# Expert-slot tail with remainders formed on TensorE and ScalarE, and the final layer norm interleaved with the row gathers

A Trainium2 kernel in raw Bass, reviewed for correctness before it was run.

## The reference

~~~python
import numpy as np
import jax
import jax.numpy as jnp
def _softmax(x, axis=-1):
    return jax.nn.softmax(x, axis=axis)
def _gelu(x):
    return jax.nn.gelu(x, approximate=True)
def _silu(x):
    return jax.nn.silu(x)
def _sigmoid(x):
    return jax.nn.sigmoid(x)
def _layernorm(x, axis=-1, eps=1e-05):
    m = jnp.mean(x, axis=axis, keepdims=True)
    v = jnp.var(x, axis=axis, keepdims=True)
    return (x - m) / jnp.sqrt(v + eps)
def _scatter_add(tgt, idx, src, axis=0):
    return tgt.at[idx].add(src)
def _segment_sum(src, seg, n):
    return jax.ops.segment_sum(src, seg, n)
kernel_name = 'mk_seq_postln_d1_jaxref_r4_d1227e'
def setup_inputs(seed: int=0):
    np.random.seed(seed)
    _w = jnp.asarray
    def _L0_attn_setup():
        import jax, jax.numpy as jnp
        import numpy as np
        import math
        N_HEAD = 16
        N_EMBD = 512
        HEAD_DIM = 128
        N_LAYER = 24
        EPS = 1e-05
        def _get_alibi_slopes(n_heads):
            def pow2(n):
                start = 2 ** (-2 ** (-(math.log2(n) - 3)))
                return [start * start ** i for i in range(n)]
            if math.log2(n_heads).is_integer():
                return pow2(n_heads)
            c = 2 ** math.floor(math.log2(n_heads))
            s = pow2(c)
            extra = _get_alibi_slopes(2 * c)
            return s + extra[0::2][:n_heads - c]
        ALIBI_SLOPES = jnp.asarray(np.array(_get_alibi_slopes(N_HEAD), dtype=np.float32))
        def rmsnorm(x, w, eps=EPS):
            xf = x.astype(jnp.float32)
            out = xf * jax.lax.rsqrt(jnp.mean(xf * xf, axis=-1, keepdims=True) + eps)
            return (out * w.astype(jnp.float32)).astype(x.dtype)
        key = jax.random.key(seed)
        ks = jax.random.split(key, 8)
        B, T, C, H, D = (2, 512, N_EMBD, N_HEAD, HEAD_DIM)
        sc = 1.0 / math.sqrt(C)
        proj_std = 0.5 / math.sqrt(C) / math.sqrt(N_LAYER)
        return {'x': jax.random.normal(ks[0], (B, T, C), jnp.float32), 'Wq': jax.random.normal(ks[1], (C, H * D), jnp.float32) * sc, 'Wk': jax.random.normal(ks[2], (C, H * D), jnp.float32) * sc, 'Wv': jax.random.normal(ks[3], (C, H * D), jnp.float32) * sc, 'Wproj': jax.random.normal(ks[4], (H * D, C), jnp.float32) * proj_std, 'q_rms_w': jnp.ones((D,), jnp.float32), 'k_rms_w': jnp.ones((D,), jnp.float32), 'subln_w': jnp.ones((D,), jnp.float32)}
    _L0_attn_in = _L0_attn_setup()
    def _L0_ffn_setup():
        import jax, jax.numpy as jnp
        import numpy as np
        NUM_EXPERTS = 8
        TOP_K = 2
        key = jax.random.key(seed)
        k1, k2, k3, k4 = jax.random.split(key, 4)
        B, T, C, E, D = (4, 512, 512, NUM_EXPERTS, 512)
        scale = 0.02
        return {'x': jax.random.normal(k1, (B, T, C), dtype=jnp.float32), 'w_router': jax.random.normal(k2, (C, E), dtype=jnp.float32) * scale, 'w_fc': jax.random.normal(k3, (E, C, D), dtype=jnp.float32) * scale, 'w_proj': jax.random.normal(k4, (E, D, C), dtype=jnp.float32) * scale}
    _L0_ffn_in = _L0_ffn_setup()
    _d = {'L0_attn_x': _L0_attn_in['x'], 'L0_attn_Wq': _L0_attn_in['Wq'], 'L0_attn_Wk': _L0_attn_in['Wk'], 'L0_attn_Wv': _L0_attn_in['Wv'], 'L0_attn_Wproj': _L0_attn_in['Wproj'], 'L0_attn_q_rms_w': _L0_attn_in['q_rms_w'], 'L0_attn_k_rms_w': _L0_attn_in['k_rms_w'], 'L0_attn_subln_w': _L0_attn_in['subln_w'], 'L0_ffn_w_router': _L0_ffn_in['w_router'], 'L0_ffn_w_fc': _L0_ffn_in['w_fc'], 'L0_ffn_w_proj': _L0_ffn_in['w_proj']}
    _x0 = _d['L0_attn_x']
    _d['L0_attn_x'] = jax.random.normal(jax.random.fold_in(jax.random.key(seed), 1), (4, 512, 512), dtype=_x0.dtype)
    del _x0
    return _d
def reference(L0_attn_x, L0_attn_Wq, L0_attn_Wk, L0_attn_Wv, L0_attn_Wproj, L0_attn_q_rms_w, L0_attn_k_rms_w, L0_attn_subln_w, L0_ffn_w_router, L0_ffn_w_fc, L0_ffn_w_proj):
    def _L0_attn_ref(x, Wq, Wk, Wv, Wproj, q_rms_w, k_rms_w, subln_w):
        import jax, jax.numpy as jnp
        import numpy as np
        import math
        N_HEAD = 16
        N_EMBD = 512
        HEAD_DIM = 128
        N_LAYER = 24
        EPS = 1e-05
        def _get_alibi_slopes(n_heads):
            def pow2(n):
                start = 2 ** (-2 ** (-(math.log2(n) - 3)))
                return [start * start ** i for i in range(n)]
            if math.log2(n_heads).is_integer():
                return pow2(n_heads)
            c = 2 ** math.floor(math.log2(n_heads))
            s = pow2(c)
            extra = _get_alibi_slopes(2 * c)
            return s + extra[0::2][:n_heads - c]
        ALIBI_SLOPES = jnp.asarray(np.array(_get_alibi_slopes(N_HEAD), dtype=np.float32))
        def rmsnorm(x, w, eps=EPS):
            xf = x.astype(jnp.float32)
            out = xf * jax.lax.rsqrt(jnp.mean(xf * xf, axis=-1, keepdims=True) + eps)
            return (out * w.astype(jnp.float32)).astype(x.dtype)
        B, T, C = x.shape
        H, D = (N_HEAD, HEAD_DIM)
        q = (x @ Wq).reshape(B, T, H, D)
        k = (x @ Wk).reshape(B, T, H, D)
        v = (x @ Wv).reshape(B, T, H, D)
        q = rmsnorm(q, q_rms_w)
        k = rmsnorm(k, k_rms_w)
        idx = jnp.arange(T)
        dist = jnp.maximum(idx[:, None] - idx[None, :], 0).astype(jnp.float32)
        bias = -dist[None, :, :] * ALIBI_SLOPES[:, None, None]
        causal = idx[:, None] >= idx[None, :]
        scale = 1.0 / math.sqrt(D)
        scores = jnp.einsum('bthd,bshd->bhts', q, k) * scale + bias[None]
        scores = jnp.where(causal[None, None], scores, -jnp.inf)
        attn = jax.nn.softmax(scores, axis=-1)
        y = jnp.einsum('bhts,bshd->bhtd', attn, v)
        y = rmsnorm(y, subln_w)
        y = y.transpose(0, 2, 1, 3).reshape(B, T, H * D)
        return y @ Wproj
    def _L0_ffn_ref(x, w_router, w_fc, w_proj):
        import jax, jax.numpy as jnp
        import numpy as np
        NUM_EXPERTS = 8
        TOP_K = 2
        B, T, C = x.shape
        E = w_fc.shape[0]
        x_flat = x.reshape(-1, C)
        N = x_flat.shape[0]
        router_logits = x_flat @ w_router
        top_vals, top_idx = jax.lax.top_k(router_logits, TOP_K)
        probs = jax.nn.softmax(top_vals, axis=-1)
        rows = jnp.arange(N)[:, None]
        w_tok = jnp.zeros((N, E), dtype=x.dtype).at[rows, top_idx].add(probs)
        h = jnp.einsum('nc,ecd->ned', x_flat, w_fc)
        h = jnp.square(jax.nn.relu(h))
        y = jnp.einsum('ned,edc->nec', h, w_proj)
        out = jnp.einsum('nec,ne->nc', y, w_tok)
        return out.reshape(B, T, C)
    x = L0_attn_x
    x = _layernorm(x + _L0_attn_ref(x, L0_attn_Wq, L0_attn_Wk, L0_attn_Wv, L0_attn_Wproj, L0_attn_q_rms_w, L0_attn_k_rms_w, L0_attn_subln_w), axis=-1)
    x = _layernorm(x + _L0_ffn_ref(x, L0_ffn_w_router, L0_ffn_w_fc, L0_ffn_w_proj), axis=-1)
    return x
_drawn_inputs = setup_inputs
def setup_inputs(seed=0):
    import zlib
    import numpy as np
    out = dict(_drawn_inputs(seed))
    spreads = {'L0_attn_q_rms_w': (1.0, 0.2),
     'L0_attn_k_rms_w': (1.0, 0.2),
     'L0_attn_subln_w': (1.0, 0.2)}
    factors = {}
    for name, (base, spread) in spreads.items():
        noise = np.random.default_rng([zlib.crc32(name.encode()), seed]).standard_normal(out[name].shape)
        drawn = base * np.exp(spread * noise) if base else spread * noise
        out[name] = jnp.asarray(drawn.astype(out[name].dtype))
    for name, factor in factors.items():
        out[name] = (out[name] * factor).astype(out[name].dtype)
    return out
~~~

## The kernel before

This version passed the check below.

Parts that the change does not touch are left out, as marked.

~~~python
from contextlib import ExitStack
import numpy as np
import concourse.bass as bass
from concourse import mybir
dt = mybir.dt
F32, F32R = dt.float32, dt.float32r
ALU = mybir.AluOpType
ACT = mybir.ActivationFunctionType
AX = mybir.AxisListType
P = 128
B, T, C = 4, 512, 512
H, D = 16, 128
EPS = 1e-5
NT = B * T // P
TB = T // P
CT = C // P
HG = 4
NHG = H // HG
GW = HG * D
MASKED = 1e30
GROUP_SLOPE = 2.0 ** (-HG / 2)
E = 8
F = 512
FT = F // P
SLOT_TILES = 2 * NT + E - 1
REGION_TILES = NT + 1
SPARE_TILE = E * REGION_TILES
CLEAR_STEPS = NT - 3
CLEARED = SLOT_TILES // CLEAR_STEPS
EARLY_PADS = 3
WHOLE = 2.0 ** 23
HALF_TILE = (P - 1) / (2.0 * P)
WB = 24
RAW = 8
W_ROUNDS = NHG * CT
YB = 4
# ... lines 37 to 44 left out
def attention_phase(nc, sem, x_t, w_all, qk_w, consts, y_scratch, ident, w_raw, w_hi, w_lo, early_loaded, subln_d, subln, yn):
# ... lines 46 to 48 left out
    with ctx:
        def sb(name, shape, dtype=F32):
            return ctx.enter_context(nc.sbuf_tensor(name, shape, dtype))
# ... lines 52 to 80 left out
        def ps(name):
            return ctx.enter_context(nc.psum_tensor(name, [P, GW], F32))
# ... lines 83 to 111 left out
        FIRST = ((1, 0), (0, CT), (2, 0))
        last_it = its - 1
        @block.sync
        def _(sp):
# ... lines 116 to 119 left out
            for m, at in FIRST[0:2]:
# ... lines 121 to 123 left out
                else:
                    sp.dma_start(w_raw[:, at:at + CT, :], first[m]).then_inc(w_first[m], 16)
            sp.dma_start(ident[:, :], ident_d).then_inc(const_loaded, 16)
            sp.dma_start(qkw[:, :], qk_w).then_inc(const_loaded, 16)
            sp.dma_start(dist[:, :], dist_d).then_inc(const_loaded, 16)
# ... lines 129 to 131 left out
            sp.wait_ge(w_ready, CT)
            sp.dma_start(w_raw[:, 0:CT, :], first[2]).then_inc(w_first[2], 16)
            for n in (2, 3):
                sp.wait_ge(x_ready, n - 1)
# ... lines 136 to 158 left out
        def _(act):
            def square(out, src, projected, count, done):
                if projected is not None:
                    act.wait_ge(projected, count)
                nc.scalar.activation(out[:, :, 0:D], src[:, :].rearrange("p (h d) -> p h d", h=HG), ACT.Square,
                                     scale=float(D) ** -0.5).then_inc(done, 1)
            def round_x(parity, loaded):
                act.wait_ge(x_loaded[parity], loaded)
                nc.scalar.activation(x_hi[:, parity, :], x_raw[:, parity, :], ACT.Copy).then_inc(x_rounded, 1)
            def round_k(parity, i, count):
                act.wait_ge(k_turned, count)
                nc.scalar.activation(
                    kt_hi[:, bass.ds(parity, 1), :, i * P:(i + 1) * P].rearrange("p a h t -> p (a h) t"),
                    kt_ps[:, :].rearrange("p (h t) -> p h t", h=HG), ACT.Copy).then_inc(k_rounded, 1)
            def round_q(i, count):
                act.wait_ge(q_turned, count)
                out = qt_first if i == 0 else qt_hi[:, :, :]
                nc.scalar.activation(out, qt_ps[:, :].rearrange("p (h t) -> p h t", h=HG),
                                     ACT.Copy, scale=q_scale[:, 0:1]).then_inc(q_rounded, 1)
            def keep_v(parity, i, count):
                act.wait_ge(v_projected, count)
# ... lines 180 to 190 left out
            for sq in (ksq, qsq):
                nc.scalar.activation(sq[:, :, D], half[:, :], ACT.Copy, scale=-2 * EPS).then_inc(set_up, 1)
            round_x(0, 16)
            round_first(*FIRST[0])
# ... lines 195 to 206 left out
            def body(it, last):
                for i in range(TB):
# ... lines 209 to 232 left out
                    if i < 3:
                        act.wait_ge(w_loaded, it * 16 + 16)
                        nc.scalar.activation(
                            one(w_hi[:, bass.ds(w_block((it // CT + 1) % 2, i, it % CT), 1), :]),
                            one(w_raw[:, bass.ds(raw_block(it, i), 1), :]), ACT.Copy).then_inc(w_rounded, 1)
                    softmax(2)
                    if ahead:
# ... lines 240 to 276 left out
        def _(dve):
            def heads(ap):
                return ap.rearrange("p (h d) -> p h d", h=HG)
            def row_means(sq, ms, squared, count, done):
                dve.wait_ge(squared, count)
                nc.vector.tensor_reduce(ms, sq[:, :, :], AX.X, ALU.add).then_inc(done, 1)
            def normalise(out, src, r, ready, count, done):
                dve.wait_ge(ready, count)
                nc.vector.tensor_tensor(heads(out), heads(src[:, :]),
                                        r.unsqueeze(2).to_broadcast([P, HG, D]), ALU.mult).then_inc(done, 1)
            def split_x(parity, count):
                dve.wait_ge(x_rounded, count)
                nc.vector.tensor_tensor(x_lo[:, parity, :], x_raw[:, parity, :], x_hi[:, parity, :],
                                        ALU.subtract).then_inc(x_ready, 1)
            def split_q(i, count):
                dve.wait_ge(q_rounded, count)
                if i == 0:
                    dve.nop(nofuse=True).then_inc(q_ready, 1)
                    return
                nc.vector.scalar_tensor_tensor(qt_lo[:, :, :].rearrange("p h t -> p (h t)"), qt_ps[:, :], q_scale[:, 0:1],
# ... lines 297 to 310 left out
            def split_first(s, m, at):
                for c in range(CT):
                    dve.wait_ge(w_rounded, s * CT + c + 1)
                    blk = w_block(0, m, c)
                    nc.vector.tensor_tensor(w_lo[:, blk, :], w_raw[:, at + c, :], w_hi[:, blk, :],
                                            ALU.subtract).then_inc(w_ready, 1)
            split_x(0, 1)
            split_first(0, *FIRST[0])
            split_first(1, *FIRST[1])
            dve.wait_ge(const_loaded, 64)
            nc.vector.tensor_tensor(q_scale[:, :], qkw[:, 0:1], qkw[:, 1:2], ALU.mult).then_inc(scale_set, 1)
            dve.wait_ge(scale_set, 1)
            nc.vector.tensor_scalar(q_scale[:, :], q_scale[:, :], -float(D) ** -0.5, None, ALU.mult)\
# ... lines 324 to 347 left out
            def body(hg, b, last):
                it = hg * B + b
                for i in range(TB):
# ... lines 351 to 383 left out
                    if i < 3:
                        dve.wait_ge(w_rounded, it * 3 + 3 * CT + i + 1)
                        blk = w_block((hg + 1) % 2, i, b)
                        nc.vector.tensor_tensor(
                            one(w_lo[:, bass.ds(blk, 1), :]), one(w_raw[:, bass.ds(raw_block(it, i), 1), :]),
                            one(w_hi[:, bass.ds(blk, 1), :]), ALU.subtract).then_inc(w_ready, 1)
            set_biases()
            with dve.Fori(0, NHG - 1) as hg:
# ... lines 392 to 401 left out
        def _(pe):
            def project(out, m, x_buf, parity, first=0, last=3 * CT):
                for s in range(first, last):
                    c, part = divmod(s, 3)
# ... lines 406 to 408 left out
                return mm
            def turn(out, src, done):
                for h in range(HG):
                    mm = nc.tensor.transpose(out[:, h * P:(h + 1) * P], src[:, h * D:(h + 1) * D], ident[:, :])
                mm.then_inc(done, 1)
            pe.wait_ge(set_up, 5)
            pe.wait_ge(x_ready, 1)
            for s, ((m, _), out, done) in enumerate(zip(FIRST, (k_ps, q_ps, v_ps),
# ... lines 417 to 423 left out
                for c in range(CT):
                    pe.wait_ge(w_ready, s * CT + c + 1)
                    mm = project(out, m, 0, 0, 3 * c, 3 * c + 3)
                mm.then_inc(done, 1)
            def body(it, last):
                for i in range(TB):
# ... lines 430 to 435 left out
                    def score(h):
                        if i == 0:
                            nc.tensor.matmul(score_ps[:, 0:width], qt_first[:, h, :], kt_first[:, h, :],
                                             start=True, stop=True).then_inc(scored, 1)
                            return
                        for part in range(3):
# ... lines 442 to 497 left out
    def wait_for_y(engine):
        engine.wait_ge(y_stored[0], 16 * (its * TB // 2 + 2))
        engine.wait_ge(y_stored[1], 16 * (its * TB // 2 + 1))
    return wait_for_y
def token_steps(engine, step):
    for s in (0, 1):
# ... lines 504 to 507 left out
    for s in (NT - 2, NT - 1):
        step(s, s % 2, s // 2)
def s_between(s, first, last):
    return first <= s <= last if isinstance(s, int) else first <= 2 and last >= NT - 3
def before_step(s, limit):
    return isinstance(s, int) and s < limit
def mixture_phase(nc, sem, y_scratch, w_last, subln, early_loaded, wait_for_y, x_d, w_router, route_consts, w_experts,
# ... lines 515 to 518 left out
    with ctx:
        def sb(name, shape, dtype=F32):
            return ctx.enter_context(nc.sbuf_tensor(name, shape, dtype))
# ... lines 522 to 563 left out
        def ps(name):
            return ctx.enter_context(nc.psum_tensor(name, [P, C], F32))
# ... lines 566 to 591 left out
        LAST = NHG - 1
        def tile_of(tiles, t):
            return tiles[t] if isinstance(t, int) else rows_of(tiles[bass.ds(t, 1), :, :])
        def route_sync(sp):
            def load_y(t, b):
                src = y_tiles[t] if isinstance(t, int) else \
                    y_tiles[bass.ds(t, 1), :, :, :].rearrange("o p g c -> (o p) g c")
                sp.dma_start(y_raw[:, b, :, :], src).then_inc(y_loaded[b], 16)
            def load_x(t, b):
                sp.dma_start(x_nat[:, b, :], tile_of(x_tiles, t)).then_inc(x_loaded[b], 16)
# ... lines 602 to 607 left out
            for dst, src in zip((before, experts, run, floors, tiles), route_consts):
                sp.dma_start(dst[:, :], src).then_inc(const_loaded, 16)
            def step(s, b, h):
                if not before_step(s, 1) and not (isinstance(s, int) and s >= NT - 2):
# ... lines 612 to 630 left out
        def route_scalar(act):
# ... lines 632 to 635 left out
            def keep_x1(t, b):
                act.wait_ge(x1_turned, t + 1)
                nc.scalar.activation(x1_t[:, :], x1_ps[:, :], ACT.Copy).then_inc(x1_t_ready, 1)
                out = x1[:, t, :] if isinstance(t, int) else one(x1[:, bass.ds(t, 1), :])
                nc.scalar.activation(out, x1_now[:, b, :], ACT.Copy).then_inc(x1_kept, 1)
            def second_weight(t, b):
                act.wait_ge(gap_ready, t + 1)
                act.wait_ge(gates_ready, t + 1)
                src = gap[:, t:t + 1] if isinstance(t, int) else gap[:, bass.ds(t, 1)]
                nc.scalar.activation(second[:, b:b + 1], src, ACT.Exp).then_inc(second_ready, 1)
            act.wait_ge(early_loaded, 32)
            for g in range(NHG):
# ... lines 648 to 664 left out
        def route_gpsimd(pool):
            def load_expert(m):
                part = slice(expert_block(0) + m * CT, expert_block(0) + (m + 1) * CT)
                src = w_experts[0, :, m * CT * F:(m + 1) * CT * F].rearrange("p (c f) -> p c f", c=CT)
                pool.dma_start(w_hi[:, part, :], src).then_inc(we_loaded[m], 16)
                pool.dma_start(w_raw[:, (1 - m) * CT:(2 - m) * CT, :], src).then_inc(we_loaded[m], 16)
            def split_expert(m):
                pool.wait_ge(we_loaded[m], 32)
                for c in range(CT):
                    blk = expert_block(0) + m * CT + c
                    nc.gpsimd.tensor_tensor(w_lo[:, blk, :], w_raw[:, (1 - m) * CT + c, :], w_hi[:, blk, :],
                                            ALU.subtract).then_inc(we_split, 1)
            pool.wait_ge(y_turned, NHG)
            load_expert(0)
# ... lines 679 to 685 left out
            def dispatch(t, b):
                pool.wait_ge(slots_ready, t + 1)
                pool.nop(nofuse=True)
                for j in range(2):
                    pool.indirect_dma_start(slots_x, bass.IndirectOffsetOnAxis(ap=slot_now[:, b, j:j + 1], axis=0),
                                            x1_now[:, b, :], None).then_inc(dispatched[b], 16)
            def send_gates(t, b):
                pool.wait_ge(gates_ready, t + 3)
                pool.nop(nofuse=True)
                for j in range(2):
                    pool.indirect_dma_start(slots_g, bass.IndirectOffsetOnAxis(ap=slot_now[:, b, j:j + 1], axis=0),
                                            gate_now[:, b, j:j + 1], None).then_inc(gates_sent[b], 16)
            def step(s, b, h):
                if not before_step(s, 1):
# ... lines 700 to 718 left out
        def route_vector(dve):
            def split_y(g, count):
                dve.wait_ge(yt_rounded, count)
                nc.vector.scalar_tensor_tensor(yt_lo[:, g, :], turn_ps[g][:, :], subln[:, 0:1],
                                               yt_hi[:, g, :], ALU.mult, ALU.subtract).then_inc(yt_ready, 1)
            def add_residual(t, b, loaded):
                dve.wait_ge(projected, t + 1)
# ... lines 726 to 732 left out
            def layernorm(t, b, sent):
# ... lines 734 to 739 left out
                nc.vector.tensor_scalar(x1_now[:, b, :], res[:, :], mean_var[:, 0:1], rstd[:, 0:1],
                                        ALU.subtract, ALU.mult).then_inc(x1_ready, 1)
            def choose(t):
                dve.wait_ge(routed, t + 1)
# ... lines 744 to 750 left out
                out = gap[:, t:t + 1] if isinstance(t, int) else gap[:, bass.ds(t, 1)]
                nc.vector.tensor_tensor(out, best[:, 1:2], best[:, 0:1], ALU.subtract).then_inc(gap_ready, 1)
                dve.wait_ge(best_placed, t + 1)
                nc.vector.tensor_copy(choice[:, :], best_at[:, 0:2]).then_inc(chosen, 1)
# ... lines 755 to 760 left out
            def gates(t, b):
                dve.wait_ge(second_ready, t + 1)
                nc.vector.tensor_scalar(either[:, :], second[:, b:b + 1], 1.0, None, ALU.add).then_inc(either_ready, 1)
                dve.wait_ge(either_ready, t + 1)
                nc.vector.reciprocal(gate_now[:, b, 0:1], either[:, :]).then_inc(first_share, 1)
# ... lines 766 to 787 left out
            def slot_tables():
# ... lines 789 to 813 left out
                then(nc.vector.tensor_copy(bases[:, :], floors[:, :].rearrange("p (e t) -> p e t", e=E)[:, :, 0]))
            dve.nop(nofuse=True).then_inc(gates_ready, 2)
            nc.vector.memset(half[:, :], -0.5).then_inc(set_up, 1)
            nc.vector.memset(eps[:, :], EPS).then_inc(set_up, 1)
# ... lines 818 to 823 left out
            for h in range(HG):
                dve.wait_ge(wp_rounded, h + 1)
                blk = proj_block(LAST * HG + h)
                nc.vector.tensor_tensor(w_lo[:, blk, :], w_raw[:, h, :], w_hi[:, blk, :],
                                        ALU.subtract).then_inc(wp_ready, 1)
            def step(s, b, h):
                turning = not (isinstance(s, int) and s == NT - 1)
                if isinstance(s, int) and s == 1:
                    dve.wait_ge(const_loaded, 96)
                    dve.nop(nofuse=True).then_inc(run_ready, 1)
                    nc.vector.tensor_copy(before_b[:, :], before[:, :]).then_inc(set_up, 1)
                if not before_step(s, 1):
# ... lines 836 to 860 left out
        def route_tensor(pe):
            def turn_y(src, g):
                for h in range(HG):
                    mm = nc.tensor.transpose(turn_ps[g][:, h * P:(h + 1) * P],
# ... lines 865 to 885 left out
            def rank(t):
                pe.wait_ge(both_ready, t + 1)
                nc.tensor.matmul(rank_ps, before_b[:, :], both[:, :], start=True, stop=True)
                nc.tensor.matmul(total_ps, ones_b[:, :], both[:, :], start=True, stop=True).then_inc(ranked, 1)
            pe.wait_ge(early_loaded, 32)
            for g in range(NHG):
# ... lines 892 to 907 left out
                        if g == 2:
                            if before_step(s, 2):
                                pe.wait_ge(const_loaded, 96)
                                pe.wait_ge(set_up, 6)
                            route(s - 1)
                        if g == 3:
                            rank(s - 1)
            token_steps(pe, step)
            turn_x1(NT - 1, 1)
            route(NT - 1)
            rank(NT - 1)
        WT = CT + FT
        gs = sb("gs", [P, YB])
        beyond = sb("beyond", [P, 2 * NT, E - 1])
        shrink = sb("shrink", [P, E - 1])
        shift = sb("shift", [P, 2 * NT])
        place_y = sb("place_y", [P, 2 * NT])
        slot_y = sb("slot_y", [P, 2, NT], dt.uint32)
        due_f = sb("due_f", [P, NT, 2])
        due = sb("due", [P, 2, NT], dt.int32)
        xs, hid, yo = y_raw[:, 0, 0:2, :], y_raw[:, 0, 2:4, :], y_raw[:, 1, :, :]
        xt_hi, ht_hi = yt_hi[:, 0:2, :], yt_hi[:, 2:4, :]
        xt_lo, ht_lo = yt_lo[:, 0:2, :], yt_lo[:, 2:4, :]
        relu = x_nat[:, 0, :]
        end_stats = sb("stats3", [P, NT, 6])
        end_mean_var = sb("mean_var3", [P, NT, 2])
        end_var = sb("var_eps3", [P, NT])
        RB, GB = 4, 8
        END_BATCHES = ((0, 4), (4, 8), (8, 12), (12, 14), (14, 16))
        end_half = sb("half3", [P, RB])
        end_rstd = sb("rstd3", [P, NT])
        minus_mean = sb("minus_mean", [P, NT])
        xt_ps, h_ps = turn_ps[0:2], turn_ps[2:4]
        ht_ps, ye_ps = [out_ps[0], x1_ps], [out_ps[1], router_ps]
        end_set_up = sem("e_set_up")
        table_done = sem("slot_step")
        slots_known = sem("slots_known")
        g_loaded = [sem(f"g_loaded{y}") for y in range(YB)]
        we_cast = sem("we_loaded")
        xs_loaded = [sem("xs_loaded0"), sem("xs_loaded1")]
        xs_turned, xt_rounded, xt_ready = sem("xs_turned"), sem("xt_rounded"), sem("xt_ready")
        up_done, relu_done, hid_ready = sem("up_done"), sem("relu_done"), sem("hid_ready")
        hid_turned, ht_rounded, ht_ready = sem("hid_turned"), sem("ht_rounded"), sem("ht_ready")
        down_done, yo_ready = sem("down_done"), sem("yo_ready")
        yo_stored = [sem(f"yo_stored{y}") for y in range(YB)]
        second_gathered = [sem(f"second_gathered{t}") for t in range(GB)]
        first_gathered, end_stats_done = [sem("first_gathered0"), sem("first_gathered1")], sem("e_stats_done")
        end_var_ready, end_var_biased, end_rstd_ready = sem("e_var_ready"), sem("e_var_biased"), sem("e_rstd_ready")
        mean_ready, fin_ready = sem("mean_ready"), sem("fin_ready")
        fin_stored = sem("fin_stored")
        g_slots = slots_g.rearrange("(k p) c -> k p c", p=P)
        y_slot = slots_y.rearrange("(k p) c -> k p c", p=P)
        out_tiles = out_d.rearrange("(t p) c -> t p c", p=P)
        LOOPED = (SLOT_TILES - 4) // YB
        def slot_steps(engine, slot_step):
            with engine.Fori(0, LOOPED) as quad:
                for y in range(YB):
                    slot_step(quad * YB + y, y % 2, quad * 2 + y // 2, y, quad)
            for k in range(YB * LOOPED, SLOT_TILES):
                slot_step(k, k % 2, k // 2, k % YB, k // YB)
        def more(k, ahead):
            return (k if isinstance(k, int) else YB * LOOPED - 1) + ahead < SLOT_TILES
        def slots_sync(sp):
            for y in range(YB):
                sp.nop(nofuse=True).then_inc(yo_stored[y], 16)
            def tile_at(k):
                return sp.value_load(from_tile[0:1, k:k + 1] if isinstance(k, int) else from_tile[0:1, bass.ds(k, 1)],
                                     min_val=0, max_val=SPARE_TILE)
            def load_rows(at, b):
                sp.dma_start(xs[:, b, :], rows_of(x_slots[bass.ds(at, 1), :, :])).then_inc(xs_loaded[b], 16)
            def load_gates(at, y):
                sp.dma_start(gs[:, y:y + 1], rows_of(g_slots[bass.ds(at, 1), :, :])).then_inc(g_loaded[y], 16)
            for b in range(2):
                sp.wait_ge(dispatched[b], 32 * (NT // 2))
            sp.wait_ge(tables_known, 1)
            for k in range(4):
                if k < EARLY_PADS:
                    sp.wait_ge(padded[k], 16)
                else:
# ... lines 987 to 1013 left out
            for t in range(NT):
                sp.wait_ge(fin_ready, t + 1)
                sp.dma_start(out_tiles[t], x1[:, t, :]).then_inc(fin_stored, 16)
            sp.wait_ge(fin_stored, 16 * NT)
        def slots_gpsimd(pool):
            def load_and_split(e, end):
                blk = expert_block(e)
                src = w_experts[e] if isinstance(e, int) else rows_of(w_experts[bass.ds(e, 1), :, :])
                if not (isinstance(e, int) and e == 1):
                    pool.dma_start(w_raw[:, :, :].rearrange("p s f -> p (s f)"), src).then_inc(raw_loaded, 16)
                pool.wait_ge(raw_loaded, 16 * e)
                if end is not None:
                    pool.wait_ge(down_done, end)
                    pool.nop(nofuse=True)
                hi = w_hi[:, blk:blk + WT, :] if isinstance(e, int) else w_hi[:, bass.ds(blk, WT), :]
                pool.dma_start(hi.rearrange("p s f -> p (s f)"), src).then_inc(we_cast, 16)
                pool.wait_ge(we_cast, 16 * e)
                for s in range(WT):
                    hi, lo = (w[:, blk + s, :] if isinstance(e, int) else one(w[:, bass.ds(blk + s, 1), :])
                              for w in (w_hi, w_lo))
                    nc.gpsimd.tensor_tensor(lo, w_raw[:, s, :], hi, ALU.subtract).then_inc(we_split, 1)
                pool.wait_ge(we_split, WT * e + WT)
            for b in range(2):
# ... lines 1037 to 1040 left out
            with pool.Fori(3, E) as e:
                end = pool.value_load(end_i[0:1, bass.ds(e - 3, 1)], min_val=1, max_val=SLOT_TILES)
                load_and_split(e, end)
            def rows_stored(j, t):
                end = pool.value_load(due[0:1, j, t:t + 1], min_val=1, max_val=SLOT_TILES)
                for y in range(YB):
                    pool.wait_ge(yo_stored[y], (end + (YB - 1 - y)) // YB * 16 + 16)
                pool.nop(nofuse=True)
            def gather(t, j, done):
                pool.indirect_dma_start(x1[:, t, :], None, slots_y,
                                        bass.IndirectOffsetOnAxis(ap=slot_y[:, j, t:t + 1], axis=0),
                                        compute_op=ALU.add).then_inc(done, 16)
            def end_inverse_std(first, last):
                pool.wait_ge(end_var_biased, last)
                nc.gpsimd.tensor_tensor(end_rstd[:, first:last], end_var[:, first:last], end_half[:, 0:last - first],
                                        ALU.pow).then_inc(end_rstd_ready, last - first)
            pool.wait_ge(slots_known, 2)
            pool.wait_ge(x1_kept, NT)
            for t in range(NT):
                if t % 2 == 0:
                    rows_stored(0, t + 1)
                gather(t, 0, first_gathered[t // GB])
            for t in range(NT):
                if t % 2 == 0:
                    rows_stored(1, t + 1)
                if t % GB == 0:
                    pool.wait_ge(first_gathered[t // GB], 16 * GB)
                if t >= GB:
                    pool.wait_ge(second_gathered[t - GB], 16)
                gather(t, 1, second_gathered[t % GB])
            pool.wait_ge(end_set_up, 1)
            for first, last in END_BATCHES:
                end_inverse_std(first, last)
        def slots_scalar(act):
            act.nop(nofuse=True).then_inc(hid_ready, 1)
            def round_x(b, count):
                act.wait_ge(xs_turned, count)
                nc.scalar.activation(xt_hi[:, b, :], xt_ps[b][:, :], ACT.Copy).then_inc(xt_rounded, 1)
            def rectify(b, k):
                act.wait_ge(up_done, k + 1)
                act.wait_ge(hid_ready, k + 1)
                nc.scalar.activation(relu[:, :], h_ps[b][:, :], ACT.Relu).then_inc(relu_done, 1)
            round_x(0, 1)
            rectify(0, 0)
            round_x(1, 2)
            def slot_step(k, b, h, y, q):
                act.wait_ge(hid_turned, k + 1)
                nc.scalar.activation(ht_hi[:, b, :], ht_ps[b][:, :], ACT.Copy).then_inc(ht_rounded, 1)
                if more(k, 1):
                    rectify(1 - b, k + 1)
                if more(k, 2):
                    round_x(b, k + 3)
                act.wait_ge(down_done, k + 1)
                act.wait_ge(yo_stored[y], q * 16 + 16)
                act.wait_ge(g_loaded[y], q * 16 + 16)
                nc.scalar.activation(yo[:, y, :], ye_ps[b][:, :], ACT.Copy, scale=gs[:, y:y + 1]).then_inc(yo_ready, 1)
            slot_steps(act, slot_step)
            for t in range(NT):
                act.wait_ge(mean_ready, t + 1)
                nc.scalar.activation(x1[:, t, :], x1[:, t, :], ACT.Identity, scale=end_rstd[:, t:t + 1],
                                     bias=minus_mean[:, t:t + 1]).then_inc(fin_ready, 1)
        def slots_vector(dve):
            steps = [0]
            def then(op):
                steps[0] += 1
                op.then_inc(table_done, 1)
                dve.wait_ge(table_done, steps[0])
            nc.vector.memset(end_half[:, :], -0.5).then_inc(end_set_up, 1)
            all_slots = slot[:, :, :].rearrange("p t j -> p (t j)")
            then(nc.vector.tensor_tensor(beyond[:, :, :], all_slots.unsqueeze(2).to_broadcast([P, 2 * NT, E - 1]),
                                         bases[:, 1:E].unsqueeze(1)
                                         .to_broadcast([P, 2 * NT, E - 1]), ALU.is_gt))
            then(nc.vector.tensor_scalar(shrink[:, :], n_tiles[:, 0:E - 1], -float(REGION_TILES), float(P),
                                         ALU.add, ALU.mult))
            then(nc.vector.tensor_tensor(beyond[:, :, :], beyond[:, :, :],
                                         shrink[:, :].unsqueeze(1).to_broadcast([P, 2 * NT, E - 1]), ALU.mult))
            then(nc.vector.tensor_reduce(shift[:, :], beyond[:, :, :], AX.X, ALU.add))
            then(nc.vector.tensor_tensor(place_y[:, :], all_slots, shift[:, :], ALU.add))
            by_rank = place_y[:, :].rearrange("p (t j) -> p t j", j=2)
# ... lines 1120 to 1122 left out
            dve.wait_ge(run_noted, NT)
            then(nc.vector.tensor_scalar(due_f[:, :, :], run_at[:, :, :], 1.0 / P, HALF_TILE, ALU.mult, ALU.add))
            then(nc.vector.tensor_scalar(due_f[:, :, :], due_f[:, :, :], WHOLE, None, ALU.add))
            for j in range(2):
                then(nc.vector.tensor_scalar(due[:, j, :], due_f[:, :, j], WHOLE + (E - 2 + j) * REGION_TILES,
                                             end_tile[:, E - 3 + j:E - 2 + j], ALU.subtract, ALU.add))
            dve.nop(nofuse=True).then_inc(slots_known, 1)
            def split_x(b, count):
                dve.wait_ge(xt_rounded, count)
                nc.vector.tensor_tensor(xt_lo[:, b, :], xt_ps[b][:, :], xt_hi[:, b, :], ALU.subtract)\
                    .then_inc(xt_ready, 1)
            def square(b, count):
                dve.wait_ge(relu_done, count)
                nc.vector.tensor_tensor(hid[:, b, :], relu[:, :], relu[:, :], ALU.mult).then_inc(hid_ready, 1)
            split_x(0, 1)
            square(0, 1)
            split_x(1, 2)
            def slot_step(k, b, h, y, q):
                dve.wait_ge(ht_rounded, k + 1)
                nc.vector.tensor_tensor(ht_lo[:, b, :], ht_ps[b][:, :], ht_hi[:, b, :], ALU.subtract)\
                    .then_inc(ht_ready, 1)
                if more(k, 1):
                    square(1 - b, k + 2)
                if more(k, 2):
                    split_x(b, k + 3)
            slot_steps(dve, slot_step)
            def aggregate(t):
                dve.wait_ge(end_stats_done, t + 1)
                nc.vector.bn_aggr(end_mean_var[:, t, :], end_stats[:, t, :]).then_inc(end_var_ready, 1)
            def bias_variance(first, last):
                dve.wait_ge(end_var_ready, last)
                nc.vector.tensor_scalar(end_var[:, first:last], end_mean_var[:, first:last, 1], EPS, None, ALU.add)\
                    .then_inc(end_var_biased, last - first)
            def scale_mean(first, last):
                dve.wait_ge(end_rstd_ready, last)
                nc.vector.scalar_tensor_tensor(minus_mean[:, first:last], end_mean_var[:, first:last, 0], -1.0,
                                               end_rstd[:, first:last], ALU.mult, ALU.mult)\
                    .then_inc(mean_ready, last - first)
            for t in range(NT):
                dve.wait_ge(second_gathered[t % GB], 16 * (t // GB + 1))
                nc.vector.bn_stats(end_stats[:, t, :], x1[:, t, :]).then_inc(end_stats_done, 1)
                if t >= 1:
                    aggregate(t - 1)
                for first, last in END_BATCHES:
                    if t == last:
                        bias_variance(first, last)
                    if t == last + 2:
                        scale_mean(first, last)
            aggregate(NT - 1)
            bias_variance(NT - 2, NT)
            scale_mean(NT - 4, NT - 2)
            scale_mean(NT - 2, NT)
        def slots_tensor(pe):
            def turn_x(b, loaded):
                pe.wait_ge(xs_loaded[b], loaded)
                for c in range(CT):
                    mm = nc.tensor.transpose(xt_ps[b][:, c * P:(c + 1) * P], xs[:, b, c * P:(c + 1) * P], ident[:, :])
                mm.then_inc(xs_turned, 1)
            def times(out, b, hi, lo, first_block):
                for c in range(CT):
                    for part in range(3):
                        a = (hi, hi, lo)[part][:, b, c * P:(c + 1) * P]
                        w = one((w_hi, w_lo, w_hi)[part][:, bass.ds(first_block + c, 1), :])
                        mm = nc.tensor.matmul(out[:, :], a, w, start=(c == part == 0), stop=(c == CT - 1 and part == 2))
                return mm
            def load_owner(k):
                at = owner[0:1, k:k + 1] if isinstance(k, int) else owner[0:1, bass.ds(k, 1)]
                return pe.value_load(at, min_val=0, max_val=E - 1)
            def up(b, e, count):
                pe.wait_ge(xt_ready, count)
                pe.wait_ge(we_split, WT * e + WT)
                times(h_ps[b], b, xt_hi, xt_lo, expert_block(e)).then_inc(up_done, 1)
            pe.wait_ge(tables_known, 1)
            turn_x(0, 16)
            up(0, load_owner(0), 1)
            turn_x(1, 16)
            def slot_step(k, b, h, y, q):
                pe.wait_ge(hid_ready, k + 2)
                for c in range(FT):
                    mm = nc.tensor.transpose(ht_ps[b][:, c * P:(c + 1) * P], hid[:, b, c * P:(c + 1) * P], ident[:, :])
                mm.then_inc(hid_turned, 1)
                if more(k, 1):
                    up(1 - b, load_owner(k + 1), k + 2)
                if more(k, 2):
                    turn_x(b, h * 16 + 32)
                e = load_owner(k)
                pe.wait_ge(ht_ready, k + 1)
                times(ye_ps[b], b, ht_hi, ht_lo, expert_block(e) + CT).then_inc(down_done, 1)
            slot_steps(pe, slot_step)
        block = ctx.enter_context(nc.Block())
        @block.sync
        def _(sp):
            route_sync(sp)
            slots_sync(sp)
        @block.scalar
        def _(act):
            route_scalar(act)
            slots_scalar(act)
        @block.gpsimd
        def _(pool):
            route_gpsimd(pool)
            slots_gpsimd(pool)
        @block.vector
        def _(dve):
            route_vector(dve)
            slots_vector(dve)
# ... lines 1229 to 1232 left out
def build(nc, a, out_d):
    y_scratch = nc.dram_tensor("y_scratch", [NHG * NT + 1, P, GW], F32).ap()
    slots_x = nc.dram_tensor("slots_x", [(SPARE_TILE + 1) * P, C], F32).ap()
    slots_g = nc.dram_tensor("slots_g", [(SPARE_TILE + 1) * P, 1], F32).ap()
    slots_y = nc.dram_tensor("slots_y", [SLOT_TILES * P, C], F32).ap()
    ctx = ExitStack()
    with ctx:
        def sem(name):
            return ctx.enter_context(nc.semaphore(name))
        def sb(name, shape, dtype=F32):
            return ctx.enter_context(nc.sbuf_tensor(name, shape, dtype))
# ... lines 1244 to 1249 left out
        early_loaded = sem("early_loaded")
        wait_for_y = attention_phase(nc, sem, a["x_t"], a["w_all"], a["qk_w"], (a["ident"], a["dist"], a["slopes"]),
                                     y_scratch, ident, w_raw, w_hi, w_lo, early_loaded, a["subln_w"], subln, x1_now)
        run_i = sb("run_i", [P, E], dt.int32)
# ... lines 1254 to 1304 left out
def kernel(**inputs):
# ... lines 1306 to 1309 left out
    aps = {n: nc.dram_tensor(f"in_{n}", v.shape, F32, kind="ExternalInput").ap() for n, v in arrays.items()}
    out_d = nc.dram_tensor("out", [B * T, C], F32, kind="ExternalOutput").ap()
# ... lines 1312 to 1315 left out
~~~

## The change

For the last three expert slots the change frees VectorE so that it can start on the final layer norm. TensorE rebuilds each lo part in PSUM as the turned tile minus its rounded copy, using the identity and a negated identity, and ScalarE copies it out and does the squaring. The inverse standard deviations move into GpSimd's second gather loop, batch by batch. VectorE then normalises each finished row tile in place with one `tensor_scalar`, replacing the `minus_mean` path through ScalarE.

~~~diff
--- before.py
+++ after.py
@@ -922,8 +922,9 @@
         shrink = sb("shrink", [P, E - 1])
         shift = sb("shift", [P, 2 * NT])
         place_y = sb("place_y", [P, 2 * NT])
         slot_y = sb("slot_y", [P, 2, NT], dt.uint32)
+        negative = sb("negative", [P, P], F32R)
         due_f = sb("due_f", [P, NT, 2])
         due = sb("due", [P, 2, NT], dt.int32)
         xs, hid, yo = y_raw[:, 0, 0:2, :], y_raw[:, 0, 2:4, :], y_raw[:, 1, :, :]
         xt_hi, ht_hi = yt_hi[:, 0:2, :], yt_hi[:, 2:4, :]
@@ -935,9 +936,8 @@
         RB, GB = 4, 8
         END_BATCHES = ((0, 4), (4, 8), (8, 12), (12, 14), (14, 16))
         end_half = sb("half3", [P, RB])
         end_rstd = sb("rstd3", [P, NT])
-        minus_mean = sb("minus_mean", [P, NT])
         xt_ps, h_ps = turn_ps[0:2], turn_ps[2:4]
         ht_ps, ye_ps = [out_ps[0], x1_ps], [out_ps[1], router_ps]
         end_set_up = sem("e_set_up")
         table_done = sem("slot_step")
@@ -948,24 +948,28 @@
         xs_turned, xt_rounded, xt_ready = sem("xs_turned"), sem("xt_rounded"), sem("xt_ready")
         up_done, relu_done, hid_ready = sem("up_done"), sem("relu_done"), sem("hid_ready")
         hid_turned, ht_rounded, ht_ready = sem("hid_turned"), sem("ht_rounded"), sem("ht_ready")
         down_done, yo_ready = sem("down_done"), sem("yo_ready")
+        negative_set, x_rest, hid_rest = sem("negative_set"), sem("x_rest"), sem("hid_rest")
         yo_stored = [sem(f"yo_stored{y}") for y in range(YB)]
         second_gathered = [sem(f"second_gathered{t}") for t in range(GB)]
         first_gathered, end_stats_done = [sem("first_gathered0"), sem("first_gathered1")], sem("e_stats_done")
         end_var_ready, end_var_biased, end_rstd_ready = sem("e_var_ready"), sem("e_var_biased"), sem("e_rstd_ready")
-        mean_ready, fin_ready = sem("mean_ready"), sem("fin_ready")
+        fin_ready = sem("fin_ready")
         fin_stored = sem("fin_stored")
         g_slots = slots_g.rearrange("(k p) c -> k p c", p=P)
         y_slot = slots_y.rearrange("(k p) c -> k p c", p=P)
         out_tiles = out_d.rearrange("(t p) c -> t p c", p=P)
         LOOPED = (SLOT_TILES - 4) // YB
+        ALONE = SLOT_TILES - 3
         def slot_steps(engine, slot_step):
             with engine.Fori(0, LOOPED) as quad:
                 for y in range(YB):
                     slot_step(quad * YB + y, y % 2, quad * 2 + y // 2, y, quad)
             for k in range(YB * LOOPED, SLOT_TILES):
                 slot_step(k, k % 2, k // 2, k % YB, k // YB)
+        def alone(k):
+            return isinstance(k, int) and k >= ALONE
         def more(k, ahead):
             return (k if isinstance(k, int) else YB * LOOPED - 1) + ahead < SLOT_TILES
         def slots_sync(sp):
             for y in range(YB):
@@ -1055,8 +1059,9 @@
                 nc.gpsimd.tensor_tensor(end_rstd[:, first:last], end_var[:, first:last], end_half[:, 0:last - first],
                                         ALU.pow).then_inc(end_rstd_ready, last - first)
             pool.wait_ge(slots_known, 2)
             pool.wait_ge(x1_kept, NT)
+            pool.wait_ge(end_set_up, 1)
             for t in range(NT):
                 if t % 2 == 0:
                     rows_stored(0, t + 1)
                 gather(t, 0, first_gathered[t // GB])
@@ -1067,13 +1072,16 @@
                     pool.wait_ge(first_gathered[t // GB], 16 * GB)
                 if t >= GB:
                     pool.wait_ge(second_gathered[t - GB], 16)
                 gather(t, 1, second_gathered[t % GB])
-            pool.wait_ge(end_set_up, 1)
-            for first, last in END_BATCHES:
-                end_inverse_std(first, last)
+                for first, last in END_BATCHES:
+                    if t == last + 1:
+                        end_inverse_std(first, last)
+            end_inverse_std(NT - 4, NT - 2)
+            end_inverse_std(NT - 2, NT)
         def slots_scalar(act):
             act.nop(nofuse=True).then_inc(hid_ready, 1)
+            nc.scalar.activation(negative[:, :], ident[:, :], ACT.Copy, scale=-1.0).then_inc(negative_set, 1)
             def round_x(b, count):
                 act.wait_ge(xs_turned, count)
                 nc.scalar.activation(xt_hi[:, b, :], xt_ps[b][:, :], ACT.Copy).then_inc(xt_rounded, 1)
             def rectify(b, k):
@@ -1085,21 +1093,26 @@
             round_x(1, 2)
             def slot_step(k, b, h, y, q):
                 act.wait_ge(hid_turned, k + 1)
                 nc.scalar.activation(ht_hi[:, b, :], ht_ps[b][:, :], ACT.Copy).then_inc(ht_rounded, 1)
+                if alone(k):
+                    act.wait_ge(hid_rest, k - ALONE + 1)
+                    nc.scalar.activation(ht_lo[:, b, :], ht_ps[b][:, :], ACT.Copy).then_inc(ht_ready, 1)
                 if more(k, 1):
                     rectify(1 - b, k + 1)
+                    if alone(k):
+                        act.wait_ge(relu_done, k + 2)
+                        nc.scalar.activation(hid[:, 1 - b, :], relu[:, :], ACT.Square).then_inc(hid_ready, 1)
                 if more(k, 2):
                     round_x(b, k + 3)
+                    if alone(k):
+                        act.wait_ge(x_rest, k - ALONE + 1)
+                        nc.scalar.activation(xt_lo[:, b, :], xt_ps[b][:, :], ACT.Copy).then_inc(xt_ready, 1)
                 act.wait_ge(down_done, k + 1)
                 act.wait_ge(yo_stored[y], q * 16 + 16)
                 act.wait_ge(g_loaded[y], q * 16 + 16)
                 nc.scalar.activation(yo[:, y, :], ye_ps[b][:, :], ACT.Copy, scale=gs[:, y:y + 1]).then_inc(yo_ready, 1)
             slot_steps(act, slot_step)
-            for t in range(NT):
-                act.wait_ge(mean_ready, t + 1)
-                nc.scalar.activation(x1[:, t, :], x1[:, t, :], ACT.Identity, scale=end_rstd[:, t:t + 1],
-                                     bias=minus_mean[:, t:t + 1]).then_inc(fin_ready, 1)
         def slots_vector(dve):
             steps = [0]
             def then(op):
                 steps[0] += 1
@@ -1137,8 +1150,10 @@
             split_x(0, 1)
             square(0, 1)
             split_x(1, 2)
             def slot_step(k, b, h, y, q):
+                if alone(k):
+                    return
                 dve.wait_ge(ht_rounded, k + 1)
                 nc.vector.tensor_tensor(ht_lo[:, b, :], ht_ps[b][:, :], ht_hi[:, b, :], ALU.subtract)\
                     .then_inc(ht_ready, 1)
                 if more(k, 1):
@@ -1152,13 +1167,13 @@
             def bias_variance(first, last):
                 dve.wait_ge(end_var_ready, last)
                 nc.vector.tensor_scalar(end_var[:, first:last], end_mean_var[:, first:last, 1], EPS, None, ALU.add)\
                     .then_inc(end_var_biased, last - first)
-            def scale_mean(first, last):
+            def normalise_rows(first, last):
                 dve.wait_ge(end_rstd_ready, last)
-                nc.vector.scalar_tensor_tensor(minus_mean[:, first:last], end_mean_var[:, first:last, 0], -1.0,
-                                               end_rstd[:, first:last], ALU.mult, ALU.mult)\
-                    .then_inc(mean_ready, last - first)
+                for t in range(first, last):
+                    nc.vector.tensor_scalar(x1[:, t, :], x1[:, t, :], end_mean_var[:, t, 0:1], end_rstd[:, t:t + 1],
+                                            ALU.subtract, ALU.mult).then_inc(fin_ready, 1)
             for t in range(NT):
                 dve.wait_ge(second_gathered[t % GB], 16 * (t // GB + 1))
                 nc.vector.bn_stats(end_stats[:, t, :], x1[:, t, :]).then_inc(end_stats_done, 1)
                 if t >= 1:
@@ -1166,33 +1181,41 @@
                 for first, last in END_BATCHES:
                     if t == last:
                         bias_variance(first, last)
                     if t == last + 2:
-                        scale_mean(first, last)
+                        normalise_rows(first, last)
             aggregate(NT - 1)
             bias_variance(NT - 2, NT)
-            scale_mean(NT - 4, NT - 2)
-            scale_mean(NT - 2, NT)
+            normalise_rows(NT - 4, NT - 2)
+            normalise_rows(NT - 2, NT)
         def slots_tensor(pe):
             def turn_x(b, loaded):
                 pe.wait_ge(xs_loaded[b], loaded)
                 for c in range(CT):
                     mm = nc.tensor.transpose(xt_ps[b][:, c * P:(c + 1) * P], xs[:, b, c * P:(c + 1) * P], ident[:, :])
                 mm.then_inc(xs_turned, 1)
-            def times(out, b, hi, lo, first_block):
+            def turn_remainder(out, src, hi, b, rounded, count, done):
+                pe.wait_ge(rounded, count)
                 for c in range(CT):
+                    nc.tensor.matmul(out[:, c * P:(c + 1) * P], src[:, b, c * P:(c + 1) * P], ident[:, :],
+                                     start=(c == 0), stop=False)
+                nc.tensor.matmul(out[:, :], negative[:, :], hi[:, b, :], start=False, stop=True).then_inc(done, 1)
+            def times(out, b, hi, lo, first_block, between=None):
+                for c in range(CT):
+                    if c == CT // 2 and between is not None:
+                        between()
                     for part in range(3):
                         a = (hi, hi, lo)[part][:, b, c * P:(c + 1) * P]
                         w = one((w_hi, w_lo, w_hi)[part][:, bass.ds(first_block + c, 1), :])
                         mm = nc.tensor.matmul(out[:, :], a, w, start=(c == part == 0), stop=(c == CT - 1 and part == 2))
                 return mm
             def load_owner(k):
                 at = owner[0:1, k:k + 1] if isinstance(k, int) else owner[0:1, bass.ds(k, 1)]
                 return pe.value_load(at, min_val=0, max_val=E - 1)
-            def up(b, e, count):
+            def up(b, e, count, between=None):
                 pe.wait_ge(xt_ready, count)
                 pe.wait_ge(we_split, WT * e + WT)
-                times(h_ps[b], b, xt_hi, xt_lo, expert_block(e)).then_inc(up_done, 1)
+                times(h_ps[b], b, xt_hi, xt_lo, expert_block(e), between).then_inc(up_done, 1)
             pe.wait_ge(tables_known, 1)
             turn_x(0, 16)
             up(0, load_owner(0), 1)
             turn_x(1, 16)
@@ -1200,15 +1223,26 @@
                 pe.wait_ge(hid_ready, k + 2)
                 for c in range(FT):
                     mm = nc.tensor.transpose(ht_ps[b][:, c * P:(c + 1) * P], hid[:, b, c * P:(c + 1) * P], ident[:, :])
                 mm.then_inc(hid_turned, 1)
+                hid_remainder, x_remainder = None, None
+                if alone(k):
+                    if k == ALONE:
+                        pe.wait_ge(negative_set, 1)
+                    def hid_remainder():
+                        turn_remainder(ht_ps[b], hid, ht_hi, b, ht_rounded, k + 1, hid_rest)
+                    def x_remainder():
+                        turn_remainder(xt_ps[b], xs, xt_hi, b, xt_rounded, k + 3, x_rest)
                 if more(k, 1):
-                    up(1 - b, load_owner(k + 1), k + 2)
+                    up(1 - b, load_owner(k + 1), k + 2, hid_remainder)
+                elif alone(k):
+                    hid_remainder()
                 if more(k, 2):
                     turn_x(b, h * 16 + 32)
                 e = load_owner(k)
                 pe.wait_ge(ht_ready, k + 1)
-                times(ye_ps[b], b, ht_hi, ht_lo, expert_block(e) + CT).then_inc(down_done, 1)
+                times(ye_ps[b], b, ht_hi, ht_lo, expert_block(e) + CT, x_remainder if more(k, 2) else None)\
+                    .then_inc(down_done, 1)
             slot_steps(pe, slot_step)
         block = ctx.enter_context(nc.Block())
         @block.sync
         def _(sp):
~~~

## The check

The check is the build for the chip, then a run in the instruction-level simulator with its race detector on. The run must end, and the outputs must be finite and agree with the reference within bounds. The ways it can end:

A. it passes
B. a data race: two accesses to the same memory (SBUF, PSUM or DRAM) that nothing orders, a PSUM bank conflict among them
C. a semaphore race: a wait that different increments can meet, or an increment or clear that is not ordered with a wait and can change what the wait sees
D. deadlock or hang: instructions wait on each other for ever, whether the build finds the cycle, the simulator stops, or the run times out
E. NaN or inf turns up in an output or on the way
F. wrong values: finite, but they differ from the reference by more than the check allows
G. a read of memory that was never written or still holds another tile's data, or an access out of bounds
H. the build refuses the kernel: no space, an operand or instruction that the hardware rules do not allow, or a check of the builder such as low-precision accumulation
I. the chip stops the program with an error

## The review, before the run

The sizes are NT = 16, SLOT_TILES = 39, LOOPED = 8 and ALONE = 36, so `alone` holds for k = 36, 37 and 38.

**Slot tail, counts.**
- `hid_ready`: the nop and VectorE's squares of slots 0..36 give 38. ScalarE's squares of 37 and 38 give 39 and 40. PE waits for k+2, at most 40. `rectify` waits for 38 before ScalarE's first increment, so the handover between engines is ordered.
- `ht_ready`: VectorE reaches 36 and ScalarE adds 37..39. PE passed 36 before it raised `hid_rest`.
- `xt_ready`: VectorE reaches 38 and ScalarE adds 39. PE waits for 38 in `up` before `x_remainder`.
- `hid_rest` reaches 1, 2, 3 and `x_rest` reaches 1, matching `k - ALONE + 1`.

**Slot tail, deadlock.** At k = 36 PE stops inside `up` for `ht_rounded` ≥ 37. ScalarE gives that before it waits for `hid_rest`. PE later stops inside the down product for `xt_rounded` ≥ 39. ScalarE gives that after `up_done` 38 and `xs_turned` 39, both already raised. No cycle.

**PSUM.** The remainder overwrites `ht_ps[b]` or `xt_ps[b]` only after `pe.wait_ge(rounded, count)`, so ScalarE's read is over. `start=(c == 0)` clears the bank's written bits, as the Trainium skill's PSUM page states. Quarters 1..3 therefore overwrite, and the negative matmul adds to all 512 columns. The interrupted groups in `h_ps` and `ye_ps` lie in other banks.

**Buffers and numerics.** `hid[0]` is rewritten only after `up_done` 39, which follows slot 36's remainder on PE. `xs[0]` has no load after slot 38. x − hi comes out as before, provided the padded rows are finite.

**Space.** `negative` adds 512 bytes per partition and `minus_mean` gives back 64. The remaining room cannot be seen.

**Final layer norm, VectorE.** Inside the loop `bias_variance` runs at t = 4, 8, 12, 14, and `normalise_rows` at t = 6, 10, 14. The calls after the loop supply bias (14,16) and rows (12,14) and (14,16). Each batch occurs once. `fin_ready` rises in row order.

**Final layer norm, GpSimd: the least trusted place.** `if t == last + 1` fires at t = 5, 9, 13 and 15. The last is batch (12,14), because 14 + 1 = 15 lies inside `range(NT)`. The line after the loop, `end_inverse_std(NT - 4, NT - 2)`, runs (12,14) a second time. It copies VectorE's tail, where the offset is `last + 2` = 16 and the batch really falls outside the loop.

`end_rstd_ready` therefore goes 4, 8, 12, 14, then 16 from the duplicate, then 18 from (14,16). Two orderings break:
- `normalise_rows(12, 14)` waits for 14, which the first run meets. The duplicate rewrites `end_rstd[:, 12:14]` after waiting only for `end_var_biased` ≥ 14. Nothing orders that write against VectorE's reads.
- `normalise_rows(14, 16)` waits for 16, which the duplicate meets. The real write of `end_rstd[:, 14:16]` brings the count to 18, and no wait covers it. VectorE may read those two columns before or while GpSimd writes them.

In time, the two earlier row normalisations probably let the small `pow` finish first, so the values may be right. The order is still missing, and the race detector should report it. All increments of this semaphore come from GpSimd in program order, so the report should concern memory rather than the semaphore. If the read came early, it would see unwritten bytes.

The gather loop itself does not deadlock: at t = last + 1 GpSimd needs only VectorE's step t = last, whose gather was already issued.

Chances: A 7%, B 77%, C 5%, D 2%, E 2%, F 1%, G 3%, H 3%, I 0%.

Forecast: B

## The result

The version failed with a data race.

~~~text
RaceCondition: Single-core race (core 0)
WRITE(rstd3) without proper synchronization with prior op WRITE(rstd3) which is Pool instruction #412, but this WRITE is only synchronized with Pool instructions through #409.
Prior Instruction I-4792 :  PL TensorTensor out=[dt.float32@rstd3_set+12:[[16, 128], [1, 2]]] in=[dt.float32@var_eps3_set+12:[[16, 128], [1, 2]], dt.float32@half3_set:[[4, 128], [1, 2]]] op=AluOpType.pow  update:S[e_rstd_ready]+=2
Current Instruction I-4794 :  PL TensorTensor out=[dt.float32@rstd3_set+12:[[16, 128], [1, 2]]] in=[dt.float32@var_eps3_set+12:[[16, 128], [1, 2]], dt.float32@half3_set:[[4, 128], [1, 2]]] op=AluOpType.pow  update:S[e_rstd_ready]+=2
~~~

## The repair

A later version passed the same check. Against the failing version:

~~~diff
--- before.py
+++ after.py
@@ -1068,19 +1068,19 @@
             for t in range(NT):
                 if t % 2 == 0:
                     rows_stored(1, t + 1)
                 if t % GB == 0:
                     pool.wait_ge(first_gathered[t // GB], 16 * GB)
                 if t >= GB:
                     pool.wait_ge(second_gathered[t - GB], 16)
                 gather(t, 1, second_gathered[t % GB])
                 for first, last in END_BATCHES:
-                    if t == last + 1:
+                    if t == last + 2:
                         end_inverse_std(first, last)
             end_inverse_std(NT - 4, NT - 2)
             end_inverse_std(NT - 2, NT)
         def slots_scalar(act):
             act.nop(nofuse=True).then_inc(hid_ready, 1)
             nc.scalar.activation(negative[:, :], ident[:, :], ACT.Copy, scale=-1.0).then_inc(negative_set, 1)
             def round_x(b, count):
                 act.wait_ge(xs_turned, count)
                 nc.scalar.activation(xt_hi[:, b, :], xt_ps[b][:, :], ACT.Copy).then_inc(xt_rounded, 1)
@@ -1175,19 +1175,19 @@
                                             ALU.subtract, ALU.mult).then_inc(fin_ready, 1)
             for t in range(NT):
                 dve.wait_ge(second_gathered[t % GB], 16 * (t // GB + 1))
                 nc.vector.bn_stats(end_stats[:, t, :], x1[:, t, :]).then_inc(end_stats_done, 1)
                 if t >= 1:
                     aggregate(t - 1)
                 for first, last in END_BATCHES:
                     if t == last:
                         bias_variance(first, last)
-                    if t == last + 2:
+                    if t == last + 3:
                         normalise_rows(first, last)
             aggregate(NT - 1)
             bias_variance(NT - 2, NT)
             normalise_rows(NT - 4, NT - 2)
             normalise_rows(NT - 2, NT)
         def slots_tensor(pe):
             def turn_x(b, loaded):
                 pe.wait_ge(xs_loaded[b], loaded)
                 for c in range(CT):
~~~

## Which parts matter

Each of these was run through the same check:

- only the part of the repair at lines 1077 to 1077 (from `if t == last + 1:`) of the failing version: passed the check
- only the part of the repair at lines 1184 to 1184 (from `if t == last + 2:`) of the failing version: failed with a data race, as before

## Why

**The fault.** In the failing version GpSimd computes the inverse standard deviations of batch (12, 14) twice. Inside the gather loop stands

`if t == last + 1:`
`    end_inverse_std(first, last)`

and `t` runs over `range(NT)`, that is 0..15. The batches ending at 4, 8, 12 and 14 therefore fire at t = 5, 9, 13 and 15. Only (14, 16) would need t = 17 and falls outside. After the loop the code runs `end_inverse_std(NT - 4, NT - 2)`, which is (12, 14) again, and then `end_inverse_std(NT - 2, NT)`.

VectorE's loop uses `last + 2`. There batch (12, 14) would need t = 16, which is outside the loop, so its tail of two calls is right. GpSimd's tail has the same two calls, but its loop has an offset one smaller.

**How the message comes about.** Both instructions in the report write `rstd3_set+12:[[16, 128], [1, 2]]`, which is columns 12 and 13, and both carry `S[e_rstd_ready]+=2`. They are the two runs of this batch.

Each run waits only for `pool.wait_ge(end_var_biased, last)` with last = 14. VectorE reaches that count in `bias_variance(12, 14)` at its t = 14, and the first run itself waits for it. The increment therefore cannot carry any news that the first run has finished.

GpSimd never waits on `end_rstd_ready`. The second write thus has no completion of the first behind it. The detector says so: it is synchronised "only" through Pool instruction #409, while the first write is #412. Program order on Pool did not count as an ordering for the detector here.

**A second consequence.** `end_rstd_ready` goes 4, 8, 12, 14, 16, 18 instead of ending at 16. The duplicate meets the wait for 16 in `normalise_rows(14, 16)`, so the real write of columns 14 and 15 is covered by no wait. The duplicate is also unordered with VectorE's reads of columns 12 and 13. The run reported the write pair, so these two pairs follow from the code and no run shows them.

**The repair.** Changing GpSimd's test to `if t == last + 2:` moves the loop's batches to t = 6, 10 and 14. Batch (12, 14) would need t = 16, so it runs only after the loop. Every batch now runs once, the counts go 4, 8, 12, 14, 16, and each wait of `normalise_rows` again stands for the write it needs. This cures the fault and does not merely silence the detector. The run with only this line passed.

VectorE's change to `if t == last + 3:` has nothing to do with the fault. Alone it failed as before. It only moves the normalising to t = 7, 11 and 15.

Keeping `last + 1` and deleting the call `end_inverse_std(NT - 4, NT - 2)` after GpSimd's loop should cure it too (not run).

**Not settled.** The report does not show which Pool instruction #409 is. No run shows whether the output values would have been wrong.

## On a chip

The reported pair of writes should do no harm by itself: both store the same values in the same partitions, and by the Trainium skill's "GPSIMD Engine Reference" each Q7 core serves its own partitions and takes the next instruction after its share of the last. The miscount is a real hazard, because by the code VectorE may read `end_rstd[:, 14:16]` before it is written and so spoil the last two row tiles. Nothing shown tells whether the timing would let that happen.

## The review in hindsight

The forecast and the cause were both right. The deciding step was to evaluate the loop test at its edge: "The last is batch (12,14), because 14 + 1 = 15 lies inside `range(NT)`", followed by the comparison with VectorE's tail, where the offset gives 16.

One pair was missed. The review set the duplicate write only "against VectorE's reads" and spoke of two broken orderings. The tool reported a third: the duplicate against the first write of the same columns, both on GpSimd.

The review treated GpSimd's program order as a reason why the report should not concern the semaphore. It did not ask whether the second `pow` waits for the first to complete. The code shows that it does not: `end_inverse_std` waits on `end_var_biased` alone, with the same count in both runs.

## What to carry to other kernels

When work moves into a loop with a look-ahead offset and a hand-written tail, list the trips on which each batch fires and check that loop and tail together cover each batch exactly once. Do this separately for every engine, since a tail that fits one offset can be wrong for another. A batch run twice also raises its semaphore early, so a later wait can be met by the wrong increment. Two writes of the same bytes on GpSimd, with no wait for the first to complete, were reported as a race here; a wait between them would not mend the count that the second one raises.
